# A change to a kernel

A Trainium2 kernel in raw Bass. Each change is traced through the code before it is run; then its result is given, and at the end why.

## The inputs

The reference program's inputs, by name, type and shape:

~~~text
x: float32 [32, 64, 512]
ctx_1024: float32 [32, 64, 128]
mask_SxS2_ff0: float32 [64, 64]
L0_attn_in_proj_w: float32 [18560, 512]
L0_attn_conv_w: float32 [10240, 1, 4]
L0_attn_conv_b: float32 [10240]
L0_attn_dt_bias: float32 [128]
L0_attn_A_log: float32 [128]
L0_attn_D: float32 [128]
L0_attn_norm_w: float32 [8192]
L0_attn_out_w: float32 [512, 8192]
L0_ffn_A: float32 [4, 16, 512]
L0_ffn_B: float32 [4, 512, 16]
L0_ffn_Wr: float32 [4, 512]
~~~

## The kernel

This version passes the check below. Parts that the changes do not touch are left out, as marked.

~~~python
import numpy as np
import concourse.bass as bass
from concourse import mybir
from contextlib import ExitStack
P = 128
NSEQ, SEQ, HID = 32, 64, 512
TOKENS = NSEQ * SEQ
KT = HID // P
HEADS, HDIM, NSTATE, GROUPS, TAPS = 128, 64, 128, 8, 4
INTER = HEADS * HDIM
HPG = HEADS // GROUPS
CPG = INTER // GROUPS // P
TB = 256
NTB = TOKENS // TB
SPB = TB // SEQ
UNITS = 2 + 2 * CPG
CONVS = 2 + CPG
EXB = 4
PARAMS = 5 * CONVS + CPG
KV, REP, HD = 8, 4, 16
EXPERTS, RANK = 4, 16
LORA_SCALE = 16.0 / 16.0 ** 0.5
MIDW = EXPERTS * RANK
NTILE = TOKENS // P
CUM_STORES = 2 * 2 * (1 + NTB // 2)
BIG = 1e30
ORDER = ["B", "C", "X0", "X1", "G0"]
# ... lines 28 to 30 left out
POS = {u: k for k, u in enumerate(ORDER)}
CONV_ORDER = [u for u in ORDER if u[0] != "G"]
CPOS = {u: k for k, u in enumerate(CONV_ORDER)}
RAW_W, RAW_O = 3, 2
REFILL = [3] + [2] * (CPG - 1) + [UNITS - 3 - 2 * (CPG - 1)]
def refilled(c):
    o = sum(REFILL[:c])
    return range(o, o + REFILL[c])
def decoder_kernel(nc, x, ctxv, amask, wt, wdt, owt, params, dtb, alog, ffa, ffb,
                   ident, c_est, c_emv, c_bd, c_v2, c_eq, out):
    F32, F32R = mybir.dt.float32, mybir.dt.float32r
    ACT, ALU, AX = mybir.ActivationFunctionType, mybir.AluOpType, mybir.AxisListType
    XN = nc.dram_tensor("xn_scr", [NTB, P, 2 * KT * TB], F32, kind="Internal").ap()
    CUMT = nc.dram_tensor("cumt_scr", [2, HEADS, TOKENS], F32, kind="Internal").ap()
    CUMR = nc.dram_tensor("cumr_scr", [NTB, 2, 2, 2, HEADS, SEQ], F32, kind="Internal").ap()
    ACC = nc.dram_tensor("acc_scr", [TOKENS, HID], F32, kind="Internal").ap()
    outer = ExitStack()
    with outer:
        def alloc(stack):
            def sb(name, shape, dt=F32):
                return stack.enter_context(nc.sbuf_tensor(name, shape, dt))
            return sb
        def sem(name):
            return outer.enter_context(nc.semaphore(name))
        sb = alloc(outer)
        id_sb = sb("id_sb", [P, P])
        half_neg = sb("half_neg", [P, 2])
        ones = sb("ones", [P, 1])
        p_in = [outer.enter_context(nc.psum_tensor(f"p_in{b}", [P, 512], F32)) for b in range(2)]
        p_tr = outer.enter_context(nc.psum_tensor("p_tr", [P, 512], F32))
        p_ex = outer.enter_context(nc.psum_tensor("p_ex", [P, 512], F32))
        p_y = outer.enter_context(nc.psum_tensor("p_y", [P, 2, 512], F32))
        p_out = [outer.enter_context(nc.psum_tensor(f"p_out{b}", [P, 512], F32)) for b in range(2)]
# ... lines 64 to 74 left out
        e_mv = sb("e_mv", [P, 2, HPG * SEQ], F32R)
# ... lines 76 to 79 left out
        decay = sb("decay", [P, EXB, 512])
# ... lines 81 to 84 left out
        x_t = sb("x_t", [P, 4, TB])
# ... lines 86 to 177 left out
        silu_done = sem("silu_done"); gate_done = sem("gate_done")
        ex_done = sem("ex_done"); exp_done = sem("exp_done"); cb_done = sem("cb_done"); cbt_done = sem("cbt_done")
        s_done = sem("s_done"); tr_done = sem("tr_done"); xtok_done = sem("xtok_done")
        y_done = sem("y_done"); yread = sem("yread"); g_done = sem("g_done");
# ... lines 182 to 194 left out
        def iterations(eng, body):
            def group(g, last_kind):
                with eng.Fori(0, NTB // 2 - 1) as m:
                    body(g, m, 0, "plain")
                    body(g, m, 1, "plain")
                body(g, NTB // 2 - 1, 0, "before" if last_kind == "refill" else "plain")
                body(g, NTB // 2 - 1, 1, last_kind)
            with eng.Fori(0, GROUPS - 1) as g:
                group(g, "refill")
            group(GROUPS - 1, "final")
        def number(g, m, b):
            return g * NTB + m * 2 + b
        def following(g, m, b, kind):
            return g + 1 if kind == "refill" else g, number(g, m, b) + 1, 1 - b, g * (NTB // 2) + m + 1 + b
        block = outer.enter_context(nc.Block())
        EST, EMV = 2 * TB, 2 * HPG * SEQ
        def pipelined(eng, front, back):
            front(0, 0, 1)
            with eng.Fori(0, NTILE // 2 - 1) as m:
                front(2 * m + 1, 1, m + 1)
                back(2 * m, 0)
                front(2 * m + 2, 0, m + 2)
                back(2 * m + 1, 1)
            front(NTILE - 1, 1, NTILE // 2)
            back(NTILE - 2, 0)
            back(NTILE - 1, 1)
        @block.sync
        def _(sp):
# ... lines 223 to 238 left out
            def raw_weights(k, g, use):
                if use is not None:
                    sp.wait_ge(wlo_done, use)
                sp.dma_start(raw_w[:, k % RAW_W, :], wt[g, k]).then_inc(raww_in[k % RAW_W], 16)
            def raw_out(c, g, use):
                if use is not None:
                    sp.wait_ge(olo_done, use)
                sp.dma_start(raw_o[:, c % RAW_O, :], owt[g, c]).then_inc(rawo_in[c % RAW_O], 16)
            sp.wait_ge(wdl_done, 1)
            for k in range(UNITS):
# ... lines 249 to 265 left out
            def load_tokens(b, tb):
                sp.dma_start(xnb[b][:, :, :, :].rearrange("p a k t -> p (a k t)").bitcast(F32), XN[tb]).then_inc(xn_in[b], 16)
            def load_acc(n, b, tb):
                sp.wait_ge(acc_st, 16 * (NTB + n))
                sp.dma_start(acb[b][:, :, :], ACC[bass.ds(tb * TB, TB), :].rearrange("(h p) d -> p h d", p=P)) \
                    .then_inc(acc_in[b], 16)
            def load_decay(g, tb):
                for a in range(2):
                    sp.dma_start(e_st[8 * a:8 * a + 8, :, :].bitcast(F32),
                                 CUMT[a, bass.ds(g * HPG, HPG), bass.ds(tb * TB, TB)].rearrange("(b h) t -> h b t", b=2)) \
                        .then_inc(e_in, 16)
                    sp.dma_start(e_mv[16 + 2 * a:18 + 2 * a, :, :].bitcast(F32).rearrange("s q (h i) -> s q h i", h=HPG),
                                 CUMR[tb, a][:, :, bass.ds(g * HPG, HPG), :].rearrange("q s h i -> s q h i")).then_inc(e_in, 16)
            def body(g, m, b, kind):
                n, tb = number(g, m, b), 2 * m + b
                if kind != "final":
                    ng, ntb = (g + 1, 0) if kind == "refill" else (g, tb + 1)
                    sp.wait_ge(ex_done, EXB * n + EXB)
                    load_decay(ng, ntb)
                    sp.wait_ge(in_done, UNITS * n + 1)
                    load_tokens(1 - b, ntb)
                if kind == "before":
                    for k in range(RAW_W):
                        raw_weights(k, g + 1, UNITS * (g + 1) + k - RAW_W + 1)
                    for c in range(RAW_O):
                        raw_out(c, g + 1, CPG * (g + 1) + c - RAW_O + 1)
                if kind == "refill":
                    for step in range(CPG + 1):
                        for k in refilled(step):
                            if k + RAW_W < UNITS:
                                raw_weights(k + RAW_W, g + 1, UNITS * (g + 1) + k + 1)
                        if step >= 2 and step - 2 + RAW_O < CPG:
                            raw_out(step - 2 + RAW_O, g + 1, CPG * (g + 1) + step - 1)
                if kind != "final":
                    load_acc(n, 1 - b, ntb)
                sp.wait_ge(acc_done, n + 1)
                sp.dma_start(ACC[bass.ds(tb * TB, TB), :].rearrange("(h p) d -> p h d", p=P), acb[b][:, :, :]) \
                    .then_inc(acc_st, 16)
            load_decay(0, 0)
# ... lines 305 to 311 left out
            def front(t, par, u):
                sp.wait_ge(tile_free, t + 1)
                sp.dma_start(x1[:, par, :], ACC[bass.ds(t * P, P), :]).then_inc(tile_in[par], 16)
                sp.dma_start(ctx_sb[:, par, :], ctxv[bass.ds(t * P, P), :]).then_inc(tile_in[par], 16)
                for h in range(2):
                    sp.dma_start(v2r[h * SEQ:(h + 1) * SEQ, par, :, :],
                                 ctxv[bass.ds(t * P, P), :].rearrange("(s t) d -> t s d", s=2)).then_inc(tile_in[par], 16)
            def back(t, par):
                pass
# ... lines 321 to 328 left out
        def _(pe):
            def mm(o, l, r, first, last):
                return nc.tensor.matmul(o, lhsT=l, rhs=r, start=first, stop=last)
            pe.wait_ge(const_in, 16 * 5)
# ... lines 333 to 349 left out
            for b in range(NTB):
                for q in range(2):
# ... lines 352 to 354 left out
                    src = d_s[:, t * P:(t + 1) * P]
                    nc.tensor.transpose(p_in[q][:, 0:P], src, id_sb[:, :]).then_inc(dtt_done, 1)
            pe.wait_ge(dtk_done, NTILE)
            def unit(name, g, n, b, u):
                k = POS[name]
                pe.wait_ge(wlo_done, UNITS * g + k + 1)
                if k == 0:
                    pe.wait_ge(xn_in[b], 16 * u)
                prev = ORDER[k - 2]
                if k >= 2 or not isinstance(n, int) or n > 0:
                    if prev[0] == "G":
                        pe.wait_ge(gate_done, CPG * n + int(prev[1:]) + 1 - (CPG if k < 2 else 0))
                    else:
                        pe.wait_ge(conv_done, CONVS * n + CPOS[prev] + 1)
                j = 0
                for w, a in ((w_hi, 0), (w_hi, 1), (w_lo, 0)):
                    for kt in range(KT):
                        ins = mm(p_in[k % 2][:, 0:TB], w[:, k, kt, :], xnb[b][:, a, kt, :], j == 0, j == 3 * KT - 1)
                        j += 1
                ins.then_inc(in_done, 1)
            def decay_block(e, n):
                if e == 0:
                    pe.wait_ge(e_in, 64 * (n + 1))
                    pe.wait_ge(cbt_done, n + 1)
                else:
                    pe.wait_ge(exp_done, EXB * n + e)
                blk, q = e // 2, e % 2
                lhs = e_st[:, blk, q * P:(q + 1) * P]
                mm(p_ex[:, :], lhs, e_mv[:, q, blk * 512:(blk + 1) * 512], True, True).then_inc(ex_done, 1)
            def state_products(n):
                pe.wait_ge(silu_done, CONVS * n + CPOS["C"] + 1)
                pe.wait_ge(exp_done, EXB * n)
                bv = b_t[:, :].rearrange("p (q s j) -> p s q j", s=2, q=2)
                cvw = c_t[:, :].rearrange("p (q s j) -> p s q j", s=2, q=2)
                for s in range(2):
                    for q in range(2):
                        ins = mm(p_ex[s * SEQ:(s + 1) * SEQ, q * SEQ:(q + 1) * SEQ], bv[:, s, q, :], cvw[:, s, q, :], True, True)
                ins.then_inc(cb_done, 1)
            for name in ("B", "C", "X0"):
                unit(name, 0, 0, 0, 1)
            state_products(0)
            decay_block(0, 0); decay_block(1, 0)
            unit("X1", 0, 0, 0, 1)
            decay_block(2, 0); decay_block(3, 0)
            unit("G0", 0, 0, 0, 1); unit("X2", 0, 0, 0, 1)
            def body(g, m, b, kind):
                n = number(g, m, b)
                C8 = CPG * n
                here = (g, n, b, g * (NTB // 2) + m + 1)
                nxt = following(g, m, b, kind)
                more = kind != "final"
                def to_tokens(c):
                    pe.wait_ge(silu_done, CONVS * n + CPOS[f"X{c}"] + 1)
                    if c:
                        pe.wait_ge(xtok_done, C8 + c)
                    else:
                        pe.wait_ge(msv_done, n)
                    for q in range(2):
                        ins = nc.tensor.transpose(p_tr[:, q * P:(q + 1) * P], x_t[:, c % 4, q * P:(q + 1) * P], id_sb[:, :])
                    ins.then_inc(tr_done, 1)
                def heads(c):
                    pe.wait_ge(s_done, EXB * n + (2 if c < CPG // 2 else 4))
                    if c:
                        pe.wait_ge(yread, C8 + c)
                    pe.wait_ge(xtok_done, C8 + c + 1)
                    pe.sem_inc(hold, 1)
                    for q in range(2):
                        for hl in range(2):
                            for s in range(2):
                                h = 2 * c + hl
                                rows = slice(s * SEQ, (s + 1) * SEQ)
                                ins = mm(p_y[hl * SEQ:(hl + 1) * SEQ, s, q * SEQ:(q + 1) * SEQ],
                                         x_tok[rows, c % 2, q, hl * SEQ:(hl + 1) * SEQ],
                                         decay[rows, (h // 8) * 2 + q, (h % 8) * SEQ:(h % 8 + 1) * SEQ], True, True)
                    ins.then_inc(y_done, 1)
                def project(c):
                    pe.wait_ge(olo_done, CPG * g + c + 1)
                    pe.wait_ge(glo_done, C8 + c + 1)
                    for h in range(2):
                        tok = slice(h * P, (h + 1) * P)
                        for j, (ga, wo) in enumerate(((g_hi, ow_hi), (g_hi, ow_lo), (g_lo, ow_hi))):
                            ins = mm(p_out[h][:, :], ga[:, c % 2, tok], wo[:, c, :], c == 0 and j == 0, c == CPG - 1 and j == 2)
                    ins.then_inc(out_done, 1)
                to_tokens(0)
                for c in range(CPG - 2):
                    unit(f"G{c + 1}", *here)
                    to_tokens(c + 1)
                    if c + 3 < CPG:
                        unit(f"X{c + 3}", *here)
                    else:
                        unit(f"G{CPG - 1}", *here)
                    heads(c)
                    if c:
                        project(c - 1)
                if more:
                    unit("B", *nxt)
                to_tokens(CPG - 1)
                if more:
                    unit("C", *nxt)
                heads(CPG - 2)
                project(CPG - 3)
                if more:
                    unit("X0", *nxt)
                    state_products(n + 1)
                heads(CPG - 1)
                if more:
                    decay_block(0, n + 1)
                project(CPG - 2)
                if more:
                    decay_block(1, n + 1)
                    unit("X1", *nxt)
                    decay_block(2, n + 1)
                project(CPG - 1)
                if more:
                    decay_block(3, n + 1)
                pe.wait_ge(ss_done, (CPG - 2) * (n + 1))
                for h in range(2):
                    tok = slice(h * P, (h + 1) * P)
                    mm(p_tr[:, h:h + 1], ss[:, tok], ones[:, :], True, False)
                    if h == 0:
                        pe.wait_ge(sq_done, C8 + CPG)
                    ins = mm(p_tr[:, h:h + 1], g_sq[:, (CPG - 1) % 3, tok], ones[:, :], False, True)
                ins.then_inc(ms_done, 1)
                if more:
                    unit("G0", *nxt)
                    unit("X2", *nxt)
            iterations(pe, body)
            pe.wait_ge(acc_done, GROUPS * NTB)
            pe.wait_ge(post_const, 16 * 7)
            def front(t, par, u):
                pe.wait_ge(qn_done, t + 1)
                pe.wait_ge(at_read, t + 1)
                for r in range(REP):
                    ins = nc.tensor.transpose(p_in[0][:, r * P:(r + 1) * P], qn[:, par, r * P:(r + 1) * P], id_sb[:, :])
                ins.then_inc(qt_done, 1)
                pe.wait_ge(mid_done, t + 1)
                nc.tensor.transpose(p_ex[:, 0:P], ctx_sb[:, par, :], id_sb[:, :]).then_inc(ct_done, 1)
                pe.wait_ge(kbd_done, 2 * (t + 1))
                pe.wait_ge(qtc_done, t + 1)
                pe.wait_ge(sc_done, REP * (t + 1))
                for r in range(REP):
                    bank = p_y[:, r, :] if r < 2 else p_out[r - 2][:, :]
                    for s in range(2):
                        rows = slice(s * SEQ, (s + 1) * SEQ)
                        ins = mm(bank[rows, :], q_t[:, par, r, rows], kbd[:, s, :, :], True, True)
                    ins.then_inc(qk_done, 1)
            def back(t, par):
# ... lines 502 to 511 left out
                pe.wait_ge(v2_done, 2 * (t + 1))
                pe.wait_ge(qtc_done, t + 2 if not isinstance(t, int) or t + 1 < NTILE else t + 1)
                for r in range(REP):
                    for gp in range(KV // 2):
# ... lines 516 to 529 left out
            with pe.Fori(0, NTILE // 2) as m:
                for par in range(2):
                    pe.wait_ge(mg_done, 2 * m + par + 1)
                    pe.wait_ge(mtc_done, 2 * m + par + 1)
                    pe.sem_inc(hold, 1)
                    nc.tensor.transpose(p_in[par][0:MIDW, 0:P], midg[:, par, :], id_sb[:, :]).then_inc(mt_done, 1)
                for par in range(2):
                    pe.wait_ge(mtc_done, 2 * m + par + 3)
                    pe.wait_ge(yo_done, 2 * m + par + 1)
                    mm(p_out[par][:, :], m_t[:, par, :], wb[:, :], True, True).then_inc(dl_done, 1)
        @block.scalar
        def _(act):
            def copy(dst, src, func=ACT.Copy, **kw):
                return nc.scalar.activation(dst, src, func, **kw)
            act.sem_inc(xst[0], 16)
# ... lines 545 to 547 left out
            act.wait_ge(wd_in, 16)
            copy(wd[:, 0, :, :].rearrange("p k c -> p (k c)"), raw_w[:, 0, :]).then_inc(wdh_done, 1)
            act.wait_ge(const_in, 16 * 5)
            with act.Fori(0, NTB) as i:
                for h in range(2):
                    act.wait_ge(xst[h], 16 * (i + 1))
                    act.wait_ge(xtr_done, 2 * i + h + 1)
                    copy(xln[:, h, 0, :, :].rearrange("p k t -> p (k t)"), p_in[h][:, :]).then_inc(xh_done, 1)
                for h in range(2):
                    act.wait_ge(dtp_done, 2 * i + h + 1)
                    copy(dtraw[:, bass.ds((2 * i + h) * P, P)], p_out[h][:, 0:P], ACT.Identity,
                         bias=dtbs[:, :]).then_inc(dtr_done, 1)
            act.wait_ge(dtr_done, NTILE)
            copy(d_s[:, :], dtraw[:, :], ACT.Abs).then_inc(act_own, 1)
            act.wait_ge(act_own, 1)
            copy(d_e[:, :], d_s[:, :], ACT.Exp, scale=-1.0).then_inc(e_done, 1)
            copy(nega[:, 0:1], als[:, :], ACT.Exp).then_inc(e_done, 1)
            def split_w(k, use, slot_uses, busy=None):
                act.wait_ge(raww_in[k % RAW_W], 16 * slot_uses)
                if busy is not None:
                    act.wait_ge(in_done, busy)
                copy(w_hi[:, k, :, :].rearrange("p k c -> p (k c)"), raw_w[:, k % RAW_W, :]).then_inc(whi_done, 1)
            def split_o(c, slot_uses, busy=None):
                act.wait_ge(rawo_in[c % RAW_O], 16 * slot_uses)
                if busy is not None:
                    act.wait_ge(out_done, busy)
                raw = raw_o[:, c % RAW_O, :]
                copy(ow_hi[:, c, :], raw[:, 0:HID], scale=raw[:, HID:HID + 1]).then_inc(ohi_done, 1)
            for k in range(UNITS):
                split_w(k, None, k // RAW_W + 1)
            for c in range(CPG):
                split_o(c, c // RAW_O + 1)
            for t in range(NTILE):
                act.wait_ge(dtt_done, t + 1)
                copy(dtk[:, t // 2, t % 2, :], p_in[t % 2][:, 0:P]).then_inc(dtk_done, 1)
            act.wait_ge(cum_st, 16 * CUM_STORES)
            act.wait_ge(dtk_done, NTILE)
            def tap0(name, n, b):
                m_ = CPOS[name]
                if m_ == 0:
                    act.wait_ge(par_done, n + 1)
                act.wait_ge(in_done, UNITS * n + POS[name] + 1)
                copy(cv[:, m_ % 5, :], p_in[POS[name] % 2][:, 0:TB], ACT.Identity,
                     bias=cpar[:, b, 5 * m_ + 4:5 * m_ + 5], scale=cpar[:, b, 5 * m_ + 3:5 * m_ + 4]).then_inc(tap0_done, 1)
            def silu(name, n):
                m_ = CPOS[name]
                act.wait_ge(conv_done, CONVS * n + m_ + 1)
                if name[0] == "X":
                    c = int(name[1:])
                    if c >= 4:
                        act.wait_ge(tr_done, CPG * n + c - 3)
                    dst = x_t[:, c % 4, :]
                else:
                    dst = (b_t if name == "B" else c_t)[:, :]
                copy(dst, cv[:, m_ % 5, :], ACT.Silu).then_inc(silu_done, 1)
            def skip(c, n, b):
                act.wait_ge(silu_done, CONVS * n + CPOS[f"X{c}"] + 1)
                copy(dx[:, c % 4, :].rearrange("p (s q i) -> p s q i", q=2, s=2),
                     x_t[:, c % 4, :].rearrange("p (q s i) -> p s q i", q=2, s=2),
                     scale=cpar[:, b, 5 * CONVS + c:5 * CONVS + c + 1]).then_inc(dx_done, 1)
            def gate(c, n):
                act.wait_ge(in_done, UNITS * n + POS[f"G{c}"] + 1)
                if c >= 4:
                    act.wait_ge(g_done, CPG * n + c - 3)
                copy(sg[:, c % 4, :], p_in[POS[f"G{c}"] % 2][:, 0:TB], ACT.Silu).then_inc(gate_done, 1)
            def exp(e, n):
                act.wait_ge(ex_done, EXB * n + e + 1)
                if not isinstance(n, int):
                    act.wait_ge(y_done, CPG * n if e >= 2 else CPG * n - CPG // 2)
                copy(decay[:, e, :], p_ex[:, :], ACT.Exp).then_inc(exp_done, 1)
            tap0("B", 0, 0); silu("B", 0); tap0("C", 0, 0); silu("C", 0)
            tap0("X0", 0, 0); silu("X0", 0); skip(0, 0, 0)
            exp(0, 0); exp(1, 0); tap0("X1", 0, 0); exp(2, 0); exp(3, 0)
            silu("X1", 0); gate(0, 0); skip(1, 0, 0); tap0("X2", 0, 0); silu("X2", 0); skip(2, 0, 0)
            def body(g, m, b, kind):
                n = number(g, m, b)
                C8 = CPG * n
                more = kind != "final"
                def square(c):
                    act.wait_ge(g_done, C8 + c + 1)
                    if c >= 3:
                        act.wait_ge(ss_done, (CPG - 2) * n + max(c - 3, 1))
                    copy(g_sq[:, c % 3, :], g_f[:, c % 3, :], ACT.Square).then_inc(sq_done, 1)
                def g_high(c):
                    act.wait_ge(g_done, C8 + c + 1)
                    if c >= 2:
                        act.wait_ge(out_done, C8 + c - 1)
                    copy(g_hi[:, c % 2, :], g_f[:, c % 3, :]).then_inc(ghi_done, 1)
                def refill_w(step):
                    if kind == "refill":
                        for k in refilled(step):
                            split_w(k, None, (UNITS // RAW_W) * (g + 1) + k // RAW_W + 1, UNITS * n + k + 1)
                def refill_o(c):
                    if kind == "refill":
                        split_o(c, (CPG // RAW_O) * (g + 1) + c // RAW_O + 1, C8 + c + 1)
                for c in range(CPG):
# ... lines 644 to 653 left out
                        refill_w(c)
                    elif c == CPG - 2:
                        if more:
                            tap0("B", n + 1, 1 - b)
                        refill_w(c)
                        if more:
                            silu("B", n + 1); tap0("C", n + 1, 1 - b)
                    else:
                        if more:
                            silu("C", n + 1); tap0("X0", n + 1, 1 - b)
                        refill_w(c)
                        if more:
                            silu("X0", n + 1); skip(0, n + 1, 1 - b)
                    if c >= 2:
                        refill_o(c - 2)
                if more:
                    exp(0, n + 1)
                g_high(CPG - 1)
                if more:
                    exp(1, n + 1)
                square(CPG - 1)
                if more:
                    tap0("X1", n + 1, 1 - b)
                    exp(2, n + 1); exp(3, n + 1)
                    silu("X1", n + 1); gate(0, n + 1); skip(1, n + 1, 1 - b)
                    tap0("X2", n + 1, 1 - b)
                    refill_w(CPG)
                    refill_o(CPG - 2)
                    silu("X2", n + 1); skip(2, n + 1, 1 - b)
                    refill_o(CPG - 1)
            iterations(act, body)
            act.wait_ge(rms_done, GROUPS * NTB)
            def front(t, par, u):
                act.wait_ge(qt_done, t + 1)
                copy(q_t[:, par, :, :].rearrange("p r t -> p (r t)"), p_in[0][:, :]).then_inc(qtc_done, 1)
                act.wait_ge(ct_done, t + 1)
                copy(ctx_t[:, par, :], p_ex[:, 0:P]).then_inc(ctc_done, 1)
            def back(t, par):
                act.wait_ge(sub_done, t + 1)
                prv = pr[:, par, :, :, :].rearrange("p r g t -> p (r g t)")
                copy(prv, prv, ACT.Exp).then_inc(pexp_done, 1)
                for r in range(REP):
                    act.wait_ge(pt_done, REP * t + r + 1)
                    copy(p_t[:, r, :, :].rearrange("p a t -> p (a t)"), (p_in[1], p_tr)[r % 2][:, :]).then_inc(ptc_done, 1)
                act.wait_ge(ft_done, t + 1)
                copy(x2[:, bass.ds(t, 1), :].rearrange("p a d -> p (a d)"), x2s[:, par, :])
                copy(f_t[:, :, :].rearrange("p k t -> p (k t)"), p_ex[:, :]).then_inc(ftc_done, 1)
                act.wait_ge(midp_done, t + 1)
                copy(mid[:, bass.ds(t, 1), :].rearrange("p a c -> p (a c)"), p_ex[:, 0:MIDW + EXPERTS]).then_inc(mid_done, 1)
            pipelined(act, front, back)
            act.wait_ge(gsub_done, 1)
            copy(gates[:, :, :], gates[:, :, :], ACT.Exp).then_inc(gexp_done, 1)
            with act.Fori(0, NTILE // 2) as m:
                for par in range(2):
                    act.wait_ge(mt_done, 2 * m + par + 1)
                    act.wait_ge(yo_done, 2 * m + par + 1)
                    copy(m_t[:, par, :], p_in[par][0:MIDW, 0:P]).then_inc(mtc_done, 1)
        @block.vector
        def _(dve):
            V = nc.vector
# ... lines 714 to 719 left out
            def link(ins):
                own[0] += 1
                ins.then_inc(dve_own, 1)
                dve.wait_ge(dve_own, own[0])
# ... lines 724 to 726 left out
            V.tensor_copy(e_st[:, :, :].rearrange("p b t -> p (b t)"), cum[:, 0:EST]).then_inc(cst_done, 1)
            V.tensor_copy(e_mv[:, :, :].rearrange("p q t -> p (q t)"), d_e[:, 0:EMV]).then_inc(cst_done, 1)
            dve.wait_ge(wdh_done, 1)
            V.tensor_tensor(wd[:, 1, :, :].rearrange("p k c -> p (k c)"), raw_w[:, 0, :],
# ... lines 731 to 776 left out
            def o_low(c, done):
                dve.wait_ge(ohi_done, done)
                raw = raw_o[:, c % RAW_O, :]
                V.scalar_tensor_tensor(ow_lo[:, c, :], raw[:, 0:HID], raw[:, HID:HID + 1], ow_hi[:, c, :].bitcast(F32),
                                       ALU.mult, ALU.subtract).then_inc(olo_done, 1)
# ... lines 782 to 785 left out
            dve.wait_ge(dtk_done, NTILE)
            def conv(name, n, b):
                m_ = CPOS[name]
                acc = cv[:, m_ % 5, :].rearrange("p (a i) -> p a i", i=SEQ)
                src = p_in[POS[name] % 2][:, 0:TB].rearrange("p (a i) -> p a i", i=SEQ)
                dve.wait_ge(tap0_done, CONVS * n + m_ + 1)
                for k in range(1, TAPS):
                    if k > 1:
                        dve.wait_ge(tap_own, 2 * (CONVS * n + m_) + k - 1)
                    ins = V.scalar_tensor_tensor(acc[:, :, k:SEQ], src[:, :, 0:SEQ - k], cpar[:, b, 5 * m_ + 3 - k:5 * m_ + 4 - k],
                                                 acc[:, :, k:SEQ], ALU.mult, ALU.add)
                    ins.then_inc(tap_own if k < TAPS - 1 else conv_done, 1)
            def products(n):
                dve.wait_ge(cb_done, n + 1)
                V.tensor_copy(cbt[:, :, :].rearrange("p q i -> p (q i)"), p_ex[:, 0:2 * SEQ]).then_inc(cbt_done, 1)
            def decayed(e, n):
                dve.wait_ge(exp_done, EXB * n + e + 1)
                if e == 0:
                    dve.wait_ge(cbt_done, n + 1)
                dv = decay[:, e, :].rearrange("p (h i) -> p h i", h=8)
                V.tensor_tensor(dv, dv, cbt[:, e % 2:e % 2 + 1, :].broadcast_to([P, 8, SEQ]), ALU.mult).then_inc(s_done, 1)
            def parameters(g, n, b):
                V.tensor_copy(cpar[:, b, :], par_all[:, bass.ds(g, 1), :].rearrange("p a k -> p (a k)")).then_inc(par_done, 1)
            def steps(g, n, tb):
                V.tensor_copy(dts[:, :, :], dtk[:, bass.ds(tb, 1), :, bass.ds(g * HPG, HPG)].rearrange("p a q h -> p (a q) h")) \
                    .then_inc(dts_done, 1)
            parameters(0, 0, 0)
            dve.wait_ge(par_done, 1)
            conv("B", 0, 0); conv("C", 0, 0); conv("X0", 0, 0)
            products(0)
            steps(0, 0, 0)
            conv("X1", 0, 0)
            decayed(0, 0); decayed(1, 0)
            conv("X2", 0, 0)
            def body(g, m, b, kind):
                n, tb = number(g, m, b), 2 * m + b
                C8 = CPG * n
                more = kind != "final"
                ng, ntb = (g + 1, 0) if kind == "refill" else (g, tb + 1)
                def x_tokens(c):
                    dve.wait_ge(tr_done, C8 + c + 1)
                    V.tensor_tensor(x_tok[:, c % 2, :, :].rearrange("p q (h d) -> p q h d", h=2),
                                    p_tr[:, 0:2 * P].rearrange("p (q h d) -> p q h d", q=2, h=2),
                                    dts[:, :, 2 * c:2 * c + 2].unsqueeze(3).broadcast_to([P, 2, 2, HDIM]), ALU.mult) \
                        .then_inc(xtok_done, 1)
                def combine(c):
                    dve.wait_ge(y_done, C8 + c + 1)
                    if c >= 3:
                        dve.wait_ge(sq_done, C8 + c - 2)
                        dve.wait_ge(glo_done, C8 + c - 2)
                    dve.wait_ge(dx_done, C8 + c + 1)
                    V.tensor_tensor(t_y[:, c % 2, :].rearrange("p (s k) -> p s k", s=2), p_y[:, :, 0:P],
                                    dx[:, c % 4, :].rearrange("p (s k) -> p s k", s=2), ALU.add).then_inc(yread, 1)
                    dve.wait_ge(yread, C8 + c + 1)
                    dve.wait_ge(gate_done, C8 + c + 1)
                    by_half = "p (q s i) -> p s q i"
                    V.tensor_tensor(g_f[:, c % 3, :].rearrange(by_half, q=2, s=2), t_y[:, c % 2, :].rearrange("p (s q i) -> p s q i", q=2, s=2),
                                    sg[:, c % 4, :].rearrange(by_half, q=2, s=2), ALU.mult).then_inc(g_done, 1)
                def refill_o(c):
                    if kind == "refill":
                        o_low(c, CPG * (g + 1) + c + 1)
                dve.wait_ge(dts_done, n + 1)
                x_tokens(0)
                for c in range(CPG):
                    if c >= 1:
                        combine(c - 1)
                    if c + 1 < CPG:
                        x_tokens(c + 1)
                    if c + 3 < CPG:
                        conv(f"X{c + 3}", n, b)
                    if c == 0:
                        decayed(2, n); decayed(3, n)
                    if more:
                        if c == CPG - 3:
                            parameters(ng, n + 1, 1 - b)
                            dve.wait_ge(par_done, n + 2)
                        elif c == CPG - 2:
                            conv("B", n + 1, 1 - b); conv("C", n + 1, 1 - b)
                        elif c == CPG - 1:
                            conv("X0", n + 1, 1 - b)
                            products(n + 1)
                            steps(ng, n + 1, ntb)
                    if c >= 2:
                        refill_o(c - 2)
                combine(CPG - 1)
                if more:
                    conv("X1", n + 1, 1 - b)
                    decayed(0, n + 1)
                dve.wait_ge(ms_done, n + 1)
                V.tensor_scalar(msv[:, :], p_tr[:, 0:2], 1.0 / (CPG * P), 1e-5, ALU.mult, ALU.add).then_inc(msv_done, 1)
                if more:
                    decayed(1, n + 1)
                dve.wait_ge(acc_in[b], 16 * (g * (NTB // 2) + m + 1))
                dve.wait_ge(out_done, C8 + CPG)
                dve.wait_ge(rms_done, n + 1)
                for h in range(2):
                    ins = V.scalar_tensor_tensor(acb[b][:, h, :], p_out[h][:, :], rms[:, h:h + 1], acb[b][:, h, :], ALU.mult, ALU.add)
                ins.then_inc(acc_done, 1)
                if more:
                    conv("X2", n + 1, 1 - b)
                refill_o(CPG - 2); refill_o(CPG - 1)
            iterations(dve, body)
            dve.wait_ge(post_const, 16 * 7)
            def layernorm(dst, src, k, by_rep=False):
                V.bn_stats(st6b[:, :], src).then_inc(lnb_own, 1)
                dve.wait_ge(lnb_own, 2 * k + 1)
                dve.sem_inc(hold, 1)
                V.bn_aggr(mvb[:, :], st6b[:, :]).then_inc(lnb_own, 1)
                dve.wait_ge(lnb_own, 2 * k + 2)
                V.tensor_scalar(veb[:, :], mvb[:, 1:2], 1e-5, None, ALU.add).then_inc(varb_done, 1)
                dve.wait_ge(rstdb_done, k + 1)
                if by_rep:
                    dst = dst.rearrange("p (r g d) -> p r g d", g=KV, r=REP)
                    src = src.rearrange("p (g r d) -> p r g d", g=KV, r=REP)
                return V.tensor_scalar(dst, src, mvb[:, 0:1], rsb[:, :], ALU.subtract, ALU.mult)
            def front(t, par, u):
                dve.wait_ge(tile_in[par], 64 * u)
                layernorm(qn[:, par, :], x1[:, par, :], 0 if (isinstance(t, int) and t == 0) else 2 * t - 1, True).then_inc(qn_done, 1)
                for r in range(REP):
                    dve.wait_ge(qk_done, REP * t + r + 1)
                    bank = p_y[:, r, :] if r < 2 else p_out[r - 2][:, :]
                    V.scalar_tensor_tensor(sc[:, par, r, :, :], bank.rearrange("p (g t) -> p g t", g=KV), HD ** -0.5,
                                           am[:, :].unsqueeze(1).broadcast_to([P, KV, SEQ]), ALU.mult, ALU.add).then_inc(sc_done, 1)
                dve.wait_ge(sc_done, REP * (t + 2))
                V.tensor_reduce(mxs[:, par, :], sc[:, par, :, :, :].rearrange("p r g t -> p (r g) t"), AX.X, ALU.max).then_inc(mx_done, 1)
# ... lines 911 to 966 left out
        def _(pool):
            T = nc.gpsimd.tensor_tensor
# ... lines 969 to 975 left out
            def w_low(k, done):
                pool.wait_ge(whi_done, done)
                T(w_lo[:, k, :, :].rearrange("p k c -> p (k c)"), raw_w[:, k % RAW_W, :],
                  w_hi[:, k, :, :].rearrange("p k c -> p (k c)").bitcast(F32), ALU.subtract).then_inc(wlo_done, 1)
            for k in range(UNITS):
                w_low(k, k + 1)
            def body(g, m, b, kind):
                n = number(g, m, b)
                C8 = CPG * n
                S6 = (CPG - 2) * n
                def refill_w(step):
                    if kind == "refill":
                        for k in refilled(step):
                            w_low(k, UNITS * (g + 1) + k + 1)
                refill_w(0)
                for c in range(CPG):
                    pool.wait_ge(ghi_done, C8 + c + 1)
                    T(g_lo[:, c % 2, :], g_f[:, c % 3, :], g_hi[:, c % 2, :].bitcast(F32), ALU.subtract).then_inc(glo_done, 1)
                    if 1 <= c < CPG - 1:
                        a = g_sq[:, 0, :] if c == 1 else ss[:, :]
                        if c > 1:
                            pool.wait_ge(ss_done, S6 + c - 1)
                        pool.wait_ge(sq_done, C8 + c + 1)
                        T(ss[:, :], a, g_sq[:, c % 3, :], ALU.add).then_inc(ss_done, 1)
                    if c + 1 < CPG:
                        refill_w(c + 1)
                pool.wait_ge(msv_done, n + 1)
                T(rms[:, :], msv[:, :], half_neg[:, :], ALU.pow).then_inc(rms_done, 1)
                refill_w(CPG)
# ... lines 1005 to 1007 left out
            def front(t, par, u):
                pool.wait_ge(varb_done, 1 if (isinstance(t, int) and t == 0) else 2 * t)
                T(rsb[:, :], veb[:, :], half_neg[:, 0:1], ALU.pow).then_inc(rstdb_done, 1)
                for s in range(2):
                    T(v2[:, par, s, :], v2r[:, par, s, :], v2m[:, :], ALU.mult).then_inc(v2_done, 1)
                for s in range(2):
                    pool.wait_ge(ctc_done, t + 1)
                    T(kbd[:, s, :, :], ctx_t[:, par, s * SEQ:(s + 1) * SEQ].unsqueeze(1).broadcast_to([P, KV, SEQ]),
                      bd[:, :].unsqueeze(2).broadcast_to([P, KV, SEQ]), ALU.mult).then_inc(kbd_done, 1)
                pool.wait_ge(mx_done, t + 1)
                T(pr[:, par, :, :, :].rearrange("p r g t -> p (r g) t"), sc[:, par, :, :, :].rearrange("p r g t -> p (r g) t"),
                  mxs[:, par, :].unsqueeze(2).broadcast_to([P, REP * KV, SEQ]), ALU.subtract).then_inc(sub_done, 1)
            def back(t, par):
                k = 2 * NTILE if (isinstance(t, int) and t == NTILE - 1) else 2 * t + 3
                pool.wait_ge(varb_done, k)
                T(rsb[:, :], veb[:, :], half_neg[:, 0:1], ALU.pow).then_inc(rstdb_done, 1)
            pipelined(pool, front, back)
def c2(a):
    return np.ascontiguousarray(a)
def kernel(**inputs):
# ... lines 1028 to 1035 left out
    def unit_rows(m, g, name):
        gate, xx, b, c = m
        if name == "B":
            return b[g * P:(g + 1) * P]
        if name == "C":
            return c[g * P:(g + 1) * P]
        src = xx if name[0] == "X" else gate
        o = (g * CPG + int(name[1:])) * P
        return src[o:o + P]
    def k_major(rows):
        return rows.T.reshape(KT, P, P).transpose(1, 0, 2).reshape(P, KT * P)
# ... lines 1047 to 1082 left out
    aps = {n: nc.dram_tensor(n, v.shape, mybir.dt.from_np(v.dtype), kind="ExternalInput").ap() for n, v in arrays.items()}
    aps["out"] = nc.dram_tensor("out", (TOKENS, HID), mybir.dt.float32, kind="ExternalOutput").ap()
# ... lines 1085 to 1088 left out
~~~

## The check

Each version is built for the chip and then run in the instruction-level simulator with its race detector on. The run must end, and the outputs must be finite and agree with the reference within bounds. A version can fail by a data race, a semaphore race, a deadlock, NaN or inf, wrong values, a read of memory that it has not written, or a refusal by the build. The simulator fills memory that was never written with NaN and refuses most reads of bytes that still belong to an earlier tile.

## Change 1, to the kernel above

~~~diff
--- before.py
+++ after.py
@@ -204,6 +204,8 @@
             group(GROUPS - 1, "final")
         def number(g, m, b):
             return g * NTB + m * 2 + b
+        def first(n):
+            return isinstance(n, int) and n == 0
         def following(g, m, b, kind):
             return g + 1 if kind == "refill" else g, number(g, m, b) + 1, 1 - b, g * (NTB // 2) + m + 1 + b
         block = outer.enter_context(nc.Block())
@@ -294,8 +296,8 @@
                         for k in refilled(step):
                             if k + RAW_W < UNITS:
                                 raw_weights(k + RAW_W, g + 1, UNITS * (g + 1) + k + 1)
-                        if step >= 2 and step - 2 + RAW_O < CPG:
-                            raw_out(step - 2 + RAW_O, g + 1, CPG * (g + 1) + step - 1)
+                        if step >= 3 and step - 3 + RAW_O < CPG:
+                            raw_out(step - 3 + RAW_O, g + 1, CPG * (g + 1) + step - 2)
                 if kind != "final":
                     load_acc(n, 1 - b, ntb)
                 sp.wait_ge(acc_done, n + 1)
@@ -361,7 +363,7 @@
                 if k == 0:
                     pe.wait_ge(xn_in[b], 16 * u)
                 prev = ORDER[k - 2]
-                if k >= 2 or not isinstance(n, int) or n > 0:
+                if k >= 2 or not first(n):
                     if prev[0] == "G":
                         pe.wait_ge(gate_done, CPG * n + int(prev[1:]) + 1 - (CPG if k < 2 else 0))
                     else:
@@ -376,45 +378,51 @@
                 if e == 0:
                     pe.wait_ge(e_in, 64 * (n + 1))
                     pe.wait_ge(cbt_done, n + 1)
-                else:
-                    pe.wait_ge(exp_done, EXB * n + e)
+                elif e == 1:
+                    pe.wait_ge(exp_done, EXB * n + 1)
+                elif e == 2 and not first(n):
+                    pe.wait_ge(yread, CPG * n)
                 blk, q = e // 2, e % 2
                 lhs = e_st[:, blk, q * P:(q + 1) * P]
-                mm(p_ex[:, :], lhs, e_mv[:, q, blk * 512:(blk + 1) * 512], True, True).then_inc(ex_done, 1)
+                mm(p_y[:, q, :] if blk else p_ex[:, :], lhs, e_mv[:, q, blk * 512:(blk + 1) * 512], True, True).then_inc(ex_done, 1)
             def state_products(n):
                 pe.wait_ge(silu_done, CONVS * n + CPOS["C"] + 1)
-                pe.wait_ge(exp_done, EXB * n)
+                if not first(n):
+                    pe.wait_ge(exp_done, EXB * n)
                 bv = b_t[:, :].rearrange("p (q s j) -> p s q j", s=2, q=2)
                 cvw = c_t[:, :].rearrange("p (q s j) -> p s q j", s=2, q=2)
                 for s in range(2):
                     for q in range(2):
                         ins = mm(p_ex[s * SEQ:(s + 1) * SEQ, q * SEQ:(q + 1) * SEQ], bv[:, s, q, :], cvw[:, s, q, :], True, True)
                 ins.then_inc(cb_done, 1)
+            def to_tokens(c, n):
+                pe.wait_ge(silu_done, CONVS * n + CPOS[f"X{c}"] + 1)
+                if c:
+                    pe.wait_ge(xtok_done, CPG * n + c)
+                elif not first(n):
+                    pe.wait_ge(msv_done, n)
+                for q in range(2):
+                    ins = nc.tensor.transpose(p_tr[:, q * P:(q + 1) * P], x_t[:, c % 4, q * P:(q + 1) * P], id_sb[:, :])
+                ins.then_inc(tr_done, 1)
             for name in ("B", "C", "X0"):
                 unit(name, 0, 0, 0, 1)
             state_products(0)
-            decay_block(0, 0); decay_block(1, 0)
+            for e in range(EXB):
+                decay_block(e, 0)
             unit("X1", 0, 0, 0, 1)
-            decay_block(2, 0); decay_block(3, 0)
             unit("G0", 0, 0, 0, 1); unit("X2", 0, 0, 0, 1)
+            to_tokens(0, 0)
             def body(g, m, b, kind):
                 n = number(g, m, b)
                 C8 = CPG * n
                 here = (g, n, b, g * (NTB // 2) + m + 1)
                 nxt = following(g, m, b, kind)
                 more = kind != "final"
-                def to_tokens(c):
-                    pe.wait_ge(silu_done, CONVS * n + CPOS[f"X{c}"] + 1)
-                    if c:
-                        pe.wait_ge(xtok_done, C8 + c)
-                    else:
-                        pe.wait_ge(msv_done, n)
-                    for q in range(2):
-                        ins = nc.tensor.transpose(p_tr[:, q * P:(q + 1) * P], x_t[:, c % 4, q * P:(q + 1) * P], id_sb[:, :])
-                    ins.then_inc(tr_done, 1)
                 def heads(c):
                     pe.wait_ge(s_done, EXB * n + (2 if c < CPG // 2 else 4))
-                    if c:
+                    if c == 0:
+                        pe.wait_ge(exp_done, EXB * (n + 1))
+                    else:
                         pe.wait_ge(yread, C8 + c)
                     pe.wait_ge(xtok_done, C8 + c + 1)
                     pe.sem_inc(hold, 1)
@@ -435,20 +443,21 @@
                         for j, (ga, wo) in enumerate(((g_hi, ow_hi), (g_hi, ow_lo), (g_lo, ow_hi))):
                             ins = mm(p_out[h][:, :], ga[:, c % 2, tok], wo[:, c, :], c == 0 and j == 0, c == CPG - 1 and j == 2)
                     ins.then_inc(out_done, 1)
-                to_tokens(0)
                 for c in range(CPG - 2):
                     unit(f"G{c + 1}", *here)
-                    to_tokens(c + 1)
+                    if c == 0:
+                        heads(0)
+                    to_tokens(c + 1, n)
                     if c + 3 < CPG:
                         unit(f"X{c + 3}", *here)
                     else:
                         unit(f"G{CPG - 1}", *here)
-                    heads(c)
                     if c:
+                        heads(c)
                         project(c - 1)
                 if more:
                     unit("B", *nxt)
-                to_tokens(CPG - 1)
+                to_tokens(CPG - 1, n)
                 if more:
                     unit("C", *nxt)
                 heads(CPG - 2)
@@ -456,17 +465,14 @@
                 if more:
                     unit("X0", *nxt)
                     state_products(n + 1)
+                    decay_block(0, n + 1)
                 heads(CPG - 1)
-                if more:
-                    decay_block(0, n + 1)
                 project(CPG - 2)
                 if more:
-                    decay_block(1, n + 1)
+                    for e in range(1, EXB):
+                        decay_block(e, n + 1)
                     unit("X1", *nxt)
-                    decay_block(2, n + 1)
                 project(CPG - 1)
-                if more:
-                    decay_block(3, n + 1)
                 pe.wait_ge(ss_done, (CPG - 2) * (n + 1))
                 for h in range(2):
                     tok = slice(h * P, (h + 1) * P)
@@ -478,6 +484,7 @@
                 if more:
                     unit("G0", *nxt)
                     unit("X2", *nxt)
+                    to_tokens(0, n + 1)
             iterations(pe, body)
             pe.wait_ge(acc_done, GROUPS * NTB)
             pe.wait_ge(post_const, 16 * 7)
@@ -611,14 +618,16 @@
                     act.wait_ge(g_done, CPG * n + c - 3)
                 copy(sg[:, c % 4, :], p_in[POS[f"G{c}"] % 2][:, 0:TB], ACT.Silu).then_inc(gate_done, 1)
             def exp(e, n):
-                act.wait_ge(ex_done, EXB * n + e + 1)
-                if not isinstance(n, int):
-                    act.wait_ge(y_done, CPG * n if e >= 2 else CPG * n - CPG // 2)
-                copy(decay[:, e, :], p_ex[:, :], ACT.Exp).then_inc(exp_done, 1)
+                act.wait_ge(ex_done, EXB * n + (e + 1 if e < 2 else EXB))
+                if not first(n):
+                    act.wait_ge(y_done, CPG * n if e == 2 else CPG * n - CPG // 2)
+                if e < 2:
+                    copy(decay[:, e, :], p_ex[:, :], ACT.Exp).then_inc(exp_done, 1)
+                else:
+                    copy(decay[:, 2:EXB, :], p_y[:, :, :], ACT.Exp).then_inc(exp_done, 2)
             tap0("B", 0, 0); silu("B", 0); tap0("C", 0, 0); silu("C", 0)
-            tap0("X0", 0, 0); silu("X0", 0); skip(0, 0, 0)
-            exp(0, 0); exp(1, 0); tap0("X1", 0, 0); exp(2, 0); exp(3, 0)
-            silu("X1", 0); gate(0, 0); skip(1, 0, 0); tap0("X2", 0, 0); silu("X2", 0); skip(2, 0, 0)
+            tap0("X0", 0, 0); exp(0, 0); exp(1, 0); exp(2, 0); tap0("X1", 0, 0)
+            silu("X0", 0); skip(0, 0, 0); silu("X1", 0); gate(0, 0); skip(1, 0, 0); tap0("X2", 0, 0); silu("X2", 0); skip(2, 0, 0)
             def body(g, m, b, kind):
                 n = number(g, m, b)
                 C8 = CPG * n
@@ -657,30 +666,27 @@
                             tap0("B", n + 1, 1 - b)
                         refill_w(c)
                         if more:
-                            silu("B", n + 1); tap0("C", n + 1, 1 - b)
+                            tap0("C", n + 1, 1 - b); silu("B", n + 1); silu("C", n + 1)
                     else:
                         if more:
-                            silu("C", n + 1); tap0("X0", n + 1, 1 - b)
+                            tap0("X0", n + 1, 1 - b)
                         refill_w(c)
                         if more:
-                            silu("X0", n + 1); skip(0, n + 1, 1 - b)
+                            exp(0, n + 1)
                     if c >= 2:
                         refill_o(c - 2)
                 if more:
-                    exp(0, n + 1)
-                g_high(CPG - 1)
+                    exp(1, n + 1)
+                g_high(CPG - 1); square(CPG - 1)
                 if more:
-                    exp(1, n + 1)
-                square(CPG - 1)
-                if more:
+                    exp(2, n + 1)
                     tap0("X1", n + 1, 1 - b)
-                    exp(2, n + 1); exp(3, n + 1)
+                    silu("X0", n + 1); skip(0, n + 1, 1 - b)
                     silu("X1", n + 1); gate(0, n + 1); skip(1, n + 1, 1 - b)
                     tap0("X2", n + 1, 1 - b)
                     refill_w(CPG)
-                    refill_o(CPG - 2)
+                    refill_o(CPG - 2); refill_o(CPG - 1)
                     silu("X2", n + 1); skip(2, n + 1, 1 - b)
-                    refill_o(CPG - 1)
             iterations(act, body)
             act.wait_ge(rms_done, GROUPS * NTB)
             def front(t, par, u):
@@ -811,12 +817,13 @@
                     .then_inc(dts_done, 1)
             parameters(0, 0, 0)
             dve.wait_ge(par_done, 1)
-            conv("B", 0, 0); conv("C", 0, 0); conv("X0", 0, 0)
+            conv("B", 0, 0); conv("C", 0, 0)
             products(0)
+            conv("X0", 0, 0)
             steps(0, 0, 0)
+            decayed(0, 0); decayed(1, 0)
             conv("X1", 0, 0)
-            decayed(0, 0); decayed(1, 0)
-            conv("X2", 0, 0)
+            decayed(2, 0); decayed(3, 0)
             def body(g, m, b, kind):
                 n, tb = number(g, m, b), 2 * m + b
                 C8 = CPG * n
@@ -846,6 +853,7 @@
                         o_low(c, CPG * (g + 1) + c + 1)
                 dve.wait_ge(dts_done, n + 1)
                 x_tokens(0)
+                conv("X2", n, b)
                 for c in range(CPG):
                     if c >= 1:
                         combine(c - 1)
@@ -853,8 +861,6 @@
                         x_tokens(c + 1)
                     if c + 3 < CPG:
                         conv(f"X{c + 3}", n, b)
-                    if c == 0:
-                        decayed(2, n); decayed(3, n)
                     if more:
                         if c == CPG - 3:
                             parameters(ng, n + 1, 1 - b)
@@ -862,19 +868,19 @@
                         elif c == CPG - 2:
                             conv("B", n + 1, 1 - b); conv("C", n + 1, 1 - b)
                         elif c == CPG - 1:
+                            products(n + 1)
                             conv("X0", n + 1, 1 - b)
-                            products(n + 1)
                             steps(ng, n + 1, ntb)
-                    if c >= 2:
-                        refill_o(c - 2)
+                    if c >= 3:
+                        refill_o(c - 3)
                 combine(CPG - 1)
                 if more:
+                    decayed(0, n + 1); decayed(1, n + 1)
                     conv("X1", n + 1, 1 - b)
-                    decayed(0, n + 1)
                 dve.wait_ge(ms_done, n + 1)
                 V.tensor_scalar(msv[:, :], p_tr[:, 0:2], 1.0 / (CPG * P), 1e-5, ALU.mult, ALU.add).then_inc(msv_done, 1)
                 if more:
-                    decayed(1, n + 1)
+                    decayed(2, n + 1)
                 dve.wait_ge(acc_in[b], 16 * (g * (NTB // 2) + m + 1))
                 dve.wait_ge(out_done, C8 + CPG)
                 dve.wait_ge(rms_done, n + 1)
@@ -882,8 +888,9 @@
                     ins = V.scalar_tensor_tensor(acb[b][:, h, :], p_out[h][:, :], rms[:, h:h + 1], acb[b][:, h, :], ALU.mult, ALU.add)
                 ins.then_inc(acc_done, 1)
                 if more:
-                    conv("X2", n + 1, 1 - b)
-                refill_o(CPG - 2); refill_o(CPG - 1)
+                    decayed(3, n + 1)
+                for c in range(CPG - 3, CPG):
+                    refill_o(c)
             iterations(dve, body)
             dve.wait_ge(post_const, 16 * 7)
             def layernorm(dst, src, k, by_rep=False):
~~~

### Trace

1. Hunks in order.
 - `first(n)` is added.
 - Sync: `raw_out` moves from step c to step c+1 (`raw_o`, `rawo_in`, `olo_done`).
 - PE `unit`: test renamed.
 - PE `decay_block`: blocks 2 and 3 go to `p_y[:, q, :]`, waiting on `yread`; `state_products` skips its wait at n=0.
 - PE `to_tokens` is hoisted. `to_tokens(0)` moves to the tail, `heads(0)` moves before `to_tokens(1)` with an `exp_done` wait, and the decay blocks move up.
 - ACT `exp`: one instruction covers `decay[:, 2:EXB, :]` from both banks, `exp_done` +2; silu, tap0, exp and refill are reordered.
 - DVE: `products` precedes `conv("X0")`, `conv("X2")` moves into its own body, `decayed(2)` and `decayed(3)` move into the previous body, and `refill_o` runs one step later.

2. Sizes: CPG=8, UNITS=18, CONVS=10, NTB=8, EXB=4, n=0..63. Lines 28 to 30 are left out; the PE issue order implies B C X0 X1 G0 X2 G1 X3 ... G6 G7.

3. `raw_out`: c' = step-1 for steps 3..8, so c'=2..7. The use is 8(g+1)+step-2 = 8(g+1)+c'-1, the same pairing as before. `range(CPG + 1)` does reach step 8, so all six loads remain.

4. `first(n)`: inside either Fori n is an expression, so the test is false. At n=62 and 63 it is an int but not 0. The old `exp` skipped its `y_done` wait for n=63; the new one takes it. The dropped waits at n=0 asked for 0.

5. Could `p_y` be overwritten while DVE reads it? For n+1, block 2 waits `yread` at 8(n+1), which only `combine(7)` of n reaches. Block 3 follows on the PE queue. ACT waits `ex_done` at 4(n+1)+4, so neither bank is written while it reads. `heads(0)` then waits `exp_done` at 4(n+2). Both directions hold. At n=0 no `yread` wait exists, but block 1 has already waited `exp_done` 1 and block 0 `cbt_done` 1, which place ACT and DVE past their preludes.

6. Could `p_ex` collide? `state_products(n+1)` waits `exp_done` 4(n+1), past `exp(1, n)`. Block 0 waits `cbt_done` n+2, after DVE's copy. Block 1 waits `exp_done` 4(n+1)+1, after `exp(0)` has read. Blocks 2 and 3 no longer use this bank.

7. `decay` slots: `heads(c)` reads index (h//8)*2+q, so c<4 uses 0 and 1, and c>=4 uses 2 and 3. `exp(0)` and `exp(1)` for n+1 wait `y_done` 8n+4; `exp(2)` waits 8n+8. This matters because `exp(0)` now runs inside trip c=7, while `heads(7)` still reads slots 2 and 3; the slots are disjoint.

8. Is the new ACT operand legal? `p_y[:, :, :]` is 2x512 fp32 over two banks, and the destination is `[P, 2, 512]`. The Trainium skill, "Advanced Engine Details and Errata", says trn2 allows one instruction to read several PSUM banks. The increment of 2: the overview lists compute semaphores as stepping by 1, while the sequencer-side `act.sem_inc(xst[0], 16)` uses a larger amount. An engine-attached 2 is therefore not proved by that line. Arithmetically it is sound: `decayed(2)` waits 4n+3, `decayed(3)` 4n+4, both met together, and no other increment can meet them.

9. Prologue for deadlock.
 - PE: B, C, X0 (`conv_done` 1), products after `silu_done` 2.
 - DVE: conv B, conv C, `products(0)` gives `cbt_done` 1.
 - Block 0, then ACT `exp(0)` after `tap0("X0")`, block 1, blocks 2 and 3 at once, `ex_done` 4, `exp_done` 4.
 - DVE: conv X0, decayed 0 and 1, conv X1 after PE's X1 and tap0, decayed 2 and 3.
 - PE: G0 on `conv_done` 3, X2 on `conv_done` 4, then `to_tokens(0,0)` on `silu_done` 3, which ACT gives before `silu("X2")`.
 - DVE body: `x_tokens(0)`, then `conv("X2", 0, 0)`, which frees ACT. No cycle.

10. First body trips: `heads(0)` needs `xtok_done` 1, available without `to_tokens(1)`. X3 waits `conv_done` 5, from the moved conv X2, which precedes DVE's wait for `tr_done` 2. Conv counts remain B, C, X0, X1, X2, ..., and `b` names the same `cpar` half that the old 1-b named from the previous body. The last body, n=63, now performs its own conv X2.

11. Tail, middle n: ACT c=6 does tap0 C, then silu B and C. PE's unit C waits neither silu. `state_products(n+1)` waits silu C, already issued before ACT's tap0 X0. DVE c=7 does `combine(6)`, `products`, conv X0. PE reaches block 0, ACT `exp(0)`; `heads(7)` waits `yread` 8n+7, already given by `combine(6)`. Project 6 needs `glo_done` 8n+7, hence g_high(6). ACT lines 644 to 653 are left out; only `g_high(CPG - 1)` is printed after the loop, and the old exp(1) also stood behind project 6. Block 2 needs `combine(7)`, which needs `heads(7)`, issued earlier. `exp(2)` follows g_high(7) and square(7), which need `combine(7)` only. `ms_done` needs square(7), issued before `exp(2)`; DVE then gets decayed(2) and decayed(3).

12. Group refill: could the delayed `o_low` close a ring? `o_low(4)` runs at DVE c=7, freeing `raw_out(6)`. `o_low(5)` runs after the accumulation. `raw_out(7)` waits `olo_done` 8(g+1)+6, so ACT's `split_o(7)` waits on DVE's tail. That tail needs `exp_done`, `out_done` 8n+8 and `rms_done`; ACT's shares (exp 2, g_high 7, square 7) are issued before `refill_o(6)`. Pool gives rms before its `refill_w(8)`. `split_o(7)` now also stands ahead of `silu("X2", n+1)`, necessary because conv X2 comes after `o_low(7)` on DVE. The ring is open. `load_acc` after step 8 feeds only the next body.

13. Mid-refill: `split_o(5)` at ACT c=7 needs `raw_out(5)`, which needs `o_low(3)` at DVE c=6, which needs `split_o(3)` at ACT c=5. `exp(0)`, ahead of `split_o(5)`, needs only DVE products after `o_low(3)`. Weights 15 and 16 load at sync steps 5 and 6, behind `raw_out(4)`, which needs `o_low(2)` at DVE c=5. All are earlier.

14. Reused SBUF: `silu("X0", n+1)` overwrites `x_t` slot 0 (X4) after conv X0, itself after DVE's `tr_done` 8n+8 wait. `dx` slot 0 was read by `combine(4)`, before that conv. `cv` slot 2 is next written by tap0 X5, whose `in_done` wait needs a PE unit issued after PE's `silu_done` wait in `to_tokens(0, n+1)`, hence after silu X0. `cbt` is rewritten by products at c=7, after decayed(3, n) much earlier on DVE, which had `s_done` waits in `heads` between. `p_tr`: `to_tokens(0, n+1)` waits `msv_done` n+1, past DVE's read of the ms columns.

15. `e_st` and `e_mv`: reload waits `ex_done` 4n+4, all four blocks complete; block 0 waits `e_in` 64(n+1). Unchanged by the bank move.

16. Weighing: no race, cycle or stale slot was found. The riskiest access is block 2 writing `p_y`, closed by `pe.wait_ge(yread, CPG * n)`, with `heads(0)` closed by `pe.wait_ge(exp_done, EXB * (n + 1))`. The residual doubt is `then_inc(exp_done, 2)` and the unprinted ACT lines. The forecast is a pass.

Verdict before the run: it passes the check (chance of passing: 85 in 100).

### Result

The version passed the check.

## Why change 1 passed

A near version deadlocked:

~~~text
DeadlockException: Deadlock detected!
simulate(): machine quiescent with 9 timeline(s) still parked — deadlock:
  Core 0: ACT waits for DVE, DVE waits for ACT.
  The program has branches, so an instruction said to be still to come may never run.
  Core 0: ACT is stuck at I-6906 (Activation, kernel.py:546): conv_done (Sem144) is 84 and must be >= 85. DVE I-7995 (TensorScalarPtr, kernel.py:798) adds 1 on each pass of its loop, and DVE is stuck in that loop at I-9162; 75 more instructions would add to it.
[cut]
~~~

From that version to this one (the hunks that bear on the fault; 11 others are left out):

~~~diff
--- before.py
+++ after.py
@@ -682,7 +686,6 @@
                     tap0("X2", n + 1, 1 - b)
                     refill_w(CPG)
-                    refill_o(CPG - 2)
+                    refill_o(CPG - 2); refill_o(CPG - 1)
                     silu("X2", n + 1); skip(2, n + 1, 1 - b)
-                    refill_o(CPG - 1)
             iterations(act, body)
             act.wait_ge(rms_done, GROUPS * NTB)
~~~

The easiest place to break was the end of a refill body. The change moves `conv("X2", n, b)` into the next DVE body, so DVE now runs `o_low(7)` first. `o_low(7)` waits for `ohi_done`, which ACT's `split_o(7)` raises. ACT's `silu("X2", n + 1)` waits for that later convolution. The passing line `refill_o(CPG - 2); refill_o(CPG - 1)` puts both splits ahead of `silu("X2", n + 1)`.

The near version kept `refill_o(CPG - 1)` after the silu. Its message gives ACT at `conv_done` 84, needing 85. That is 10·8 + 4 + 1, the X2 convolution of n=8, requested from n=7, the first refill body. DVE is likely at `o_low(7)` waiting for `ohi_done` 16; that part is cut. The message does state that each engine waits for the other. In the original kernel, DVE ran `conv("X2", n + 1, 1 - b)` before `refill_o(CPG - 2); refill_o(CPG - 1)`, which protected ACT's old order.

The deciding rule comes from the code and the message: a wait stalls every later instruction of its in-order engine.

The bank move also holds: block 2 waits for `yread` 8(n+1), and `heads(0)` for all four exponentials.

The trace in hindsight. The forecast was right. Step 12 decided it, naming the exact order.

Step 11, "which need `combine(7)` only", is false: g_high(7) also waits for `out_done` 8n+6, and square(7) for `ss_done` 6n+4. Both come from earlier work.

Step 13, "behind `raw_out(4)`", is false for weight 15: step 5 loads weights 14 and 15 before `raw_out(4)`; weight 16 is behind it. Step 13, "needs only DVE products", is false: `exp(0)` also waits for `y_done` 8n+4, and its block for `e_in`.

Step 2 inferred the order from left-out lines, and step 11 leaned on unprinted ACT lines. The pass settles `then_inc(exp_done, 2)` and the two-bank read for the build and simulator; on a chip, not run.

To carry over. When a convolution moves behind refill work on one engine, find each wait for its count on the other engine and check that the increments the refill work needs are issued before that wait, especially in the refill body.
